# A change to a kernel

A Trainium2 kernel in Tile. Each change is traced through the code before it is run; then its result is given, and at the end why.

## The inputs

From the reference program:

~~~python
kernel_name = 'mk_decoder_postln_d1_seqx_r8_2ddfc9'
~~~

The reference program's inputs, by name, type and shape:

~~~text
x: float32 [16, 128, 256]
ctx_2048: float32 [16, 128, 256]
mask_Bx1xSxS_fk0: float32 [16, 1, 128, 128]
L0_attn_Wqkv: float32 [768, 256]
L0_attn_bqkv: float32 [768]
L0_attn_Wo: float32 [256, 256]
L0_attn_bo: float32 [256]
L0_xattn_Wq: float32 [256, 256]
L0_xattn_Wk: float32 [256, 256]
L0_xattn_Wv: float32 [256, 256]
L0_xattn_Wo: float32 [256, 256]
L0_xattn_gate: float32 [1, 32, 1, 1]
L0_ffn_wq: float32 [256, 2048]
L0_ffn_bq: float32 [2048]
L0_ffn_wk: float32 [256, 2048]
L0_ffn_bk: float32 [2048]
L0_ffn_wv: float32 [256, 2048]
L0_ffn_bv: float32 [2048]
L0_ffn_wo: float32 [2048, 256]
L0_ffn_bo: float32 [256]
L0_ffn_ln1_w: float32 [256]
L0_ffn_ln1_b: float32 [256]
L0_ffn_ln2_w: float32 [256]
L0_ffn_ln2_b: float32 [256]
L0_ffn_w_gate: float32 [256, 4]
L0_ffn_we1: float32 [4, 256, 256]
L0_ffn_be1: float32 [4, 256]
L0_ffn_we2: float32 [4, 256, 256]
L0_ffn_be2: float32 [4, 256]
~~~

## The kernel

This version passes the check below. Lines that stand in the diff are not repeated here, as marked.

~~~python
import math
from contextlib import ExitStack
import numpy as np
import concourse.bass as bass
import concourse.tile as tile
from concourse import mybir
from concourse._compat import with_exitstack
from concourse.masks import make_causal_mask, make_identity
F32 = mybir.dt.float32
AF = mybir.ActivationFunctionType
ALU = mybir.AluOpType
AX = mybir.AxisListType
PSUM = bass.MemoryType.PSUM
P = 128
B, T, C = 16, 128, 256
H1, D1 = 16, 16
H2, D2 = 32, 8
H3, D3 = 16, 128
E, I = 4, 256
FMIN = float(np.finfo(np.float32).min)
# ... lines 21 to 29 stand in the diff
    a = ap.unsqueeze(axis)
    shape = list(a.shape)
    shape[axis] = n
    return a.to_broadcast(shape)
@with_exitstack
def kernel_body(ctx, tc, ins, out):
    nc = tc.nc
    mm = nc.tensor.matmul
    tr = nc.tensor.transpose
    vec, act, pool = nc.vector, nc.scalar, nc.gpsimd
    const = ctx.enter_context(tc.tile_pool(name="const", bufs=1))
    unit = ctx.enter_context(tc.tile_pool(name="unit", bufs=1))
# ... lines 42 to 48 stand in the diff
        if src is not None:
            nc.sync.dma_start(out=t, in_=src)
        return t
    ident = ctile([P, P], "ident")
    make_identity(nc, ident)
    causal = ctile([P, P], "causal")
    make_causal_mask(nc, causal, mask_val=NEG)
    mhalf = ctile([P, 1], "mhalf")
    pool.memset(mhalf, -0.5)
# ... lines 58 to 64 stand in the diff
        mv = small.tile([P, 2], F32, tag="mv", name="mv")
        vec.bn_aggr(out=mv, in_=st)
        rs = small.tile([P, 1], F32, tag="rs", name="rs")
        pool.tensor_scalar(rs, mv[:, 1:2], EPS, None, ALU.add)
        pool.tensor_tensor(rs, rs, mhalf, ALU.pow)
        vec.tensor_scalar(o, y, mv[:, 0:1], rs, ALU.subtract, ALU.mult)
    def transpose_c(src, dst):
        ps = new_mm("tc")
        for c in range(2):
            tr(ps[:, c * P : (c + 1) * P], src[:, c * P : (c + 1) * P], ident)
        act.copy(dst, ps[:, 0:256].rearrange("p (c t) -> p c t", c=2))
    def heads8(s):
# ... lines 77 to 103 stand in the diff
        else:
            vec.tensor_copy(ps, pt)
# ... lines 106 to 116 stand in the diff
    w1 = ctile([P, 2, 3 * C], "w1", ins["w1qkvT"].rearrange("(c p) o -> p c o", p=P))
    bqkv = ctile([P, 3 * C], "bqkv", ins["b1qkv"].partition_broadcast(P))
    cs1 = ctile([P, D1], "cs1", ins["cos1"])
    sn1 = ctile([P, D1], "sn1", ins["sin1"])
    load(1)
    wo1 = ctile([P, 2, C], "wo1", ins["w1oT"].rearrange("(c p) o -> p c o", p=P))
    bo1 = ctile([P, C], "bo1", ins["b1o"].partition_broadcast(P))
    w2 = ctile([P, 2, 3 * C], "w2")
    for i, k in enumerate(("w2q", "w2k", "w2v")):
        nc.sync.dma_start(out=w2[:, :, i * C : (i + 1) * C], in_=ins[k].rearrange("(c p) o -> p c o", p=P))
    cs2 = ctile([P, D2], "cs2", ins["cos2"])
    sn2 = ctile([P, D2], "sn2", ins["sin2"])
# ... lines 129 to 154 stand in the diff
        uv = u.rearrange("p (h d) -> p h d", d=d)
# ... lines 156 to 175 stand in the diff
            mm(ps[:, 0 : hi - lo], lhsT=xT[:, c, :], rhs=w[:, c, lo:hi], start=c == 0, stop=c == 1)
        return ps
    def values(v, at, d, ps_view, bias=None):
        src = ps_view.rearrange("p (h d) -> p h d", d=d)
        if bias is None:
# ... lines 181 to 189 stand in the diff
        return pr.rearrange("p (h d) -> p h d", d=32)
    def batch(b, s):
        x, ct, mk = loaded.pop(b)
        pool.tensor_scalar(mk, mk, FMIN, None, ALU.max)
        xT = s2.tile([P, 2, T], F32, tag="cT", name="xT", bufs=2 * NS)
        transpose_c(x, xT)
        pool.tensor_tensor(x, x, bo1, ALU.add)
        ps = project(xT, w1, 0, 2 * C, "qk1")
        qkb = s2.tile([P, 2 * C], F32, tag="qkb", name="qkb1")
        vec.tensor_tensor(qkb, ps, bqkv[:, 0 : 2 * C], ALU.add)
# ... lines 200 to 227 stand in the diff
                    mm(
                        pv[32 * i : 32 * i + 32, g * P : (g + 1) * P],
# ... lines 230 to 236 stand in the diff
        yield
        oT = s2.tile([P, 2, T], F32, tag="cT", name="oT1", bufs=2 * NS)
        transpose_c(o, oT)
        ps = project(oT, wo1, 0, C, "y1")
        y = new_row("y1")
        vec.tensor_tensor(y, ps[:, 0:C], x, ALU.add)
# ... lines 243 to 253 stand in the diff
        ps = project(xT, w2, 0, 2 * C, "qk2")
        qkb = s2.tile([P, 2 * C], F32, tag="qkb", name="qkb2")
        act.copy(qkb, ps)
# ... lines 257 to 289 stand in the diff
            w = small.tile([P, 16, 2, D2], F32, tag="w2", name="w2", bufs=2)
            src = pr[:, :, 0 : 2 * D2 + 2].rearrange("p h (a d) -> p h a d", a=2)[:, :, :, 0:D2]
            vec.tensor_tensor(w, src, bc(r, 3, D2), ALU.mult)
            pool.tensor_tensor(
                o[:, c * P : (c + 1) * P].rearrange("p (h d) -> p h d", d=D2), w[:, :, 0, :], w[:, :, 1, :], ALU.add
# ... lines 295 to 316 stand in the diff
    x2, done = {}, set()
    def stream(s):
        for b in range(s, B, NS):
            if b + NS < B and b + NS not in loaded:
                load(b + NS)
            yield from batch(b, s)
    def cols(k, name, n):
        return ctile([P, n], name, ins[k])
    cs3 = cols("cos3", "cs3", T)
    sn3 = cols("sin3", "sn3", T)
    bq3, bk3, bv3 = (cols(k, k, H3) for k in ("b3q", "b3k", "b3v"))
    ln1w, ln1b, ln2w, ln2b = (cols(k, k, 2) for k in ("ln1w", "ln1b", "ln2w", "ln2b"))
    be1 = cols("be1", "be1", 2 * E)
    bo3 = ctile([P, C], "bo3", ins["b3o"].partition_broadcast(P))
    be2 = ctile([E, C], "be2", ins["be2"])
    wg = ctile([P, 2, E], "wg", ins["w_gate"].rearrange("(c p) e -> p c e", p=P))
    low = ctile([P, E, E], "low", ins["low"])
    upp = ctile([P, E, E], "upp", ins["upp"])
    def norm_transposed(hT, i, row, w, bias):
        xn = new_row("xn")
        normalize(xn, row)
        ps = new_mm("tn")
        for c in range(2):
            tr(ps[:, c * P : (c + 1) * P], xn[:, c * P : (c + 1) * P], ident)
            act.activation(
                hT[:, c, i * T : (i + 1) * T], ps[:, c * P : (c + 1) * P], AF.Identity,
                bias=bias[:, c : c + 1], scale=w[:, c : c + 1],
            )
    def tok(ap):
        return ap.rearrange("p (b t) -> p b t", t=T)
    def new_hT(name):
        return g2.tile([P, 2, 512], F32, tag="hT", name=name)
    def last_attention(bs):
        n = len(bs)
        N = n * T
        hp = 512 // N
        hT = new_hT("hT1")
        h1 = {}
        for i, b in enumerate(bs):
            norm_transposed(hT, i, x2[b], ln1w, ln1b)
            h1[b] = g2.tile([P, C], F32, tag="h1", name=f"h1_{b}", bufs=5)
            pool.tensor_tensor(h1[b], x2[b], bo3, ALU.add)
            yield
        wp, wop = {}, {}
        def load_pair(p):
            if p < H3 // 2:
                wp[p] = g2.tile([P, 3, 2, C], F32, tag="w3", name=f"w3_{p}")
                nc.sync.dma_start(out=wp[p], in_=ins["w3"][p])
        def rotated(hs, k, bias):
            ps = new_mm("qk3p")
            for j, h in enumerate(hs):
                for c in range(2):
                    mm(
# ... lines 370 to 376 stand in the diff
                vec.scalar_tensor_tensor(tok(r[:, at]), tok(ps[:, at]), bias[:, h : h + 1], bc(cs3, 1, n), ALU.add, ALU.mult)
                act.activation(sw[0:64, at], ps[64:128, at], AF.Identity, bias=bias[64:128, h : h + 1])
                act.activation(sw[64:128, at], ps[0:64, at], AF.Identity, bias=bias[0:64, h : h + 1])
# ... lines 380 to 386 stand in the diff
                    for c in range(2):
                        mm(
                            ps[:, i * C : (i + 1) * C],
# ... lines 390 to 414 stand in the diff
                for hh in range(4):
                    mm(ps[:, 0:C], lhsT=oT[hh][:, i * T : (i + 1) * T], rhs=wop[qd * 2 + hh // 2][:, hh % 2, :], start=hh == 0, stop=hh == 3)
                vec.tensor_tensor(h1[b], h1[b], ps[:, 0:C], ALU.add)
        load_pair(0)
# ... lines 419 to 449 stand in the diff
                yield
            if prev is not None:
                oTs += finish_unit(*prev)
                yield
                if len(oTs) == 4:
# ... lines 455 to 461 stand in the diff
            pool.tensor_tensor(x2[b], x2[b], h1[b], ALU.add)
            yield
        hT2[bs] = hT
    hT2 = {}
    def experts(bs):
        n = len(bs)
        N = n * T
        hT = hT2.pop(bs)
        we = {}
        def load_expert(e):
            if e < E:
                we[e] = g2.tile([P, 4, C], F32, tag="we", name=f"we_{e}")
                nc.sync.dma_start(out=we[e], in_=ins["we"][e])
        load_expert(0)
        load_expert(1)
        ps = new_mm("gate")
        for i in range(n):
            for c in range(2):
                mm(ps[:, i * E : (i + 1) * E], lhsT=hT[:, c, i * T : (i + 1) * T], rhs=wg[:, c, :], start=c == 0, stop=c == 1)
        def gt(name, shape=(P, n, E)):
            return small.tile(list(shape), F32, tag=name, name=name, bufs=2)
        def over_e(name, t, op):
            r = gt(name, (P, n))
            vec.tensor_reduce(r, t, AX.X, op)
            return r
        pr = gt("pr")
        lg = ps[:, 0 : n * E].rearrange("p (b e) -> p b e", e=E)
        m = over_e("gm", lg, ALU.max)
        vec.tensor_tensor(pr, lg, bc(m, 2, E), ALU.subtract)
        yield
        act.activation(pr, pr, AF.Exp)
        r = over_e("gs", pr, ALU.add)
        vec.reciprocal(r, r)
        vec.tensor_tensor(pr, pr, bc(r, 2, E), ALU.mult)
        yield
        ge = gt("ge", (P, n, E, E))
        gr = gt("gr", (P, n, E, E))
        pj, pe = bc(pr, 2, E), bc(pr, 3, E)
        vec.tensor_tensor(ge, pj, pe, ALU.is_ge)
        vec.tensor_tensor(gr, pj, pe, ALU.is_gt)
        flat = "p b e j -> p b (e j)"
        vec.tensor_tensor(ge.rearrange(flat), ge.rearrange(flat), bc(low.rearrange("p e j -> p (e j)"), 1, n), ALU.mult)
        vec.tensor_tensor(gr.rearrange(flat), gr.rearrange(flat), bc(upp.rearrange("p e j -> p (e j)"), 1, n), ALU.mult)
        vec.tensor_tensor(ge, ge, gr, ALU.add)
        comb = gt("comb")
        vec.tensor_reduce(comb, ge, AX.X, ALU.add)
        vec.tensor_scalar(comb, comb, 2.0, None, ALU.is_lt)
        m = over_e("gm", pr, ALU.max)
        vec.tensor_tensor(pr, pr, bc(m, 2, E), ALU.subtract)
        yield
        act.activation(pr, pr, AF.Exp)
        vec.tensor_tensor(comb, comb, pr, ALU.mult)
        r = over_e("gs", comb, ALU.add)
        vec.reciprocal(r, r)
        vec.tensor_tensor(comb, comb, bc(r, 2, E), ALU.mult)
        yield
        ps = new_mm("combT")
        for i in range(n):
            tr(ps[0:E, i * T : (i + 1) * T], comb[:, i, :], ident)
        combT = g2.tile([P, 512], F32, tag="sw", name="combT")
        act.copy(combT[0:E, 0:N], ps[0:E, 0:N])
        for i, b in enumerate(bs):
            ps = new_mm("be2p")
            mm(ps[:, 0:C], lhsT=combT[0:E, i * T : (i + 1) * T], rhs=be2, start=True, stop=True)
# ... lines 526 to 542 stand in the diff
        for b in bs:
            xo = new_row("xo")
            normalize(xo, x2[b])
            nc.sync.dma_start(out=out[b], in_=xo)
            yield
    groups, b = [], 0
    for n in GROUPS:
        groups.append(tuple(range(b, b + n)))
        b += n
    running = [stream(s) for s in range(NS)]
    def first_two():
        g = running.pop(0)
        if next(g, done) is not done:
            running.append(g)
# ... lines 557 to 578 stand in the diff
    def pair(ang, d):
        cos, sin = np.cos(ang).astype(f), np.sin(ang).astype(f)
        sin[:, : d // 2] *= -1
        return cos, sin
    pos = np.arange(1, T + 1, dtype=f)[:, None]
    theta = np.power(f(10000.0), -(f(2.0) ** np.arange(D1 // 2, dtype=f)) / f(D1)).astype(f)
    a1 = np.concatenate([pos * theta] * 2, -1)
    def angles(d):
        inv = (f(1.0) / f(10000.0) ** (np.arange(0, d, 2, dtype=f) / f(d))).astype(f)
        return np.concatenate([np.outer(np.arange(T, dtype=f), inv).astype(f)] * 2, -1)
    t = {}
    t["cos1"], t["sin1"] = pair(a1, D1)
    t["cos2"], t["sin2"] = pair(angles(D2), D2)
# ... lines 592 to 597 stand in the diff
def kernel(**inputs):
    import concourse.bacc as _bacc
    from concourse.bass_utils import run_bass_kernel_spmd as _run
    def a(k):
        return np.asarray(inputs[k])
    def by_part(v):
        return v.reshape(-1, P).T
    f = "L0_ffn_"
    arrays = {
        "x": a("x"),
        "ctxT": a("ctx_2048").transpose(0, 2, 1),
        "mask": a("mask_Bx1xSxS_fk0"),
        "w1qkvT": a("L0_attn_Wqkv").T,
        "b1qkv": a("L0_attn_bqkv"),
        "w1oT": a("L0_attn_Wo").T.reshape(2, 4, 2, D1, C).transpose(1, 0, 2, 3, 4).reshape(C, C),
        "b1o": a("L0_attn_bo"),
        "w2q": a("L0_xattn_Wq"),
        "w2k": a("L0_xattn_Wk"),
        "w2v": a("L0_xattn_Wv"),
        "w2o": a("L0_xattn_Wo"),
        "gate": a("L0_xattn_gate").reshape(H2),
        "b3q": by_part(a(f + "bq")),
        "b3k": by_part(a(f + "bk")),
        "w3": np.stack([a(f + k).reshape(2, P, 8, C).transpose(2, 1, 0, 3) for k in ("wq", "wk", "wv")], 2),
        "b3v": by_part(a(f + "bv")),
        "w3o": a(f + "wo").reshape(8, 2, P, C).transpose(0, 2, 1, 3),
        "b3o": a(f + "bo"),
        "ln1w": by_part(a(f + "ln1_w")),
        "ln1b": by_part(a(f + "ln1_b")),
        "ln2w": by_part(a(f + "ln2_w")),
        "ln2b": by_part(a(f + "ln2_b")),
        "w_gate": a(f + "w_gate"),
        "we": np.stack([a(f + k).reshape(E, 2, P, C) for k in ("we1", "we2")], 1).reshape(E, 4, P, C).transpose(0, 2, 1, 3),
        "be1": by_part(a(f + "be1").reshape(E * I)),
        "be2": a(f + "be2"),
        **_tables(),
    }
    nc = _bacc.Bacc("TRN2", target_bir_lowering=False, num_devices=1)
    sent, ins = {}, {}
    for k, v in arrays.items():
        v = np.ascontiguousarray(v)
        sent[f"in_{k}"] = v
        ins[k] = nc.dram_tensor(f"in_{k}", v.shape, mybir.dt.from_np(v.dtype), kind="ExternalInput").ap()
    out = nc.dram_tensor("out_0", (B, T, C), F32, kind="ExternalOutput").ap()
    with tile.TileContext(nc) as tc:
        kernel_body(tc, ins, out)
    r = _run(nc, [sent], core_ids=[0])
    return r.results[0]["out_0"]
~~~

## The check

Each version is built for the chip and then run in the instruction-level simulator with its race detector on. The run must end, and the outputs must be finite and agree with the reference within bounds. A version can fail by a data race, a semaphore race, a deadlock, NaN or inf, wrong values, a read of memory that it has not written, or a refusal by the build. The simulator fills memory that was never written with NaN and refuses most reads of bytes that still belong to an earlier tile. Tile gives a tile its slot at its first write; tiles of one tag take their slots in the order in which the code first writes them, while other ready work may be reordered; a deadlock over slots is found when the kernel is built. The race detector takes semaphore waits and drains, with what follows from them, as order. Queue order serves between TensorE's matmuls and transposes, except in the row-tile case below; on another engine it does not order a compute instruction's write after an earlier compute instruction's read, whatever the distance. It also counts as data races, when nothing orders them, two engines on one PSUM bank and 32-partition quadrant, reads included; two matmuls from different row tiles of one tiling mode into one bank and quadrant; and two Pool instructions in which different Q7 cores both read or both write the same 16 partitions, the cores being counted from each operand's start partition. A wait on an engine's compute instruction covers its earlier compute instructions. Most reads of SBUF or PSUM bytes last written under another tensor's name are refused, padding included.

## Change 1, to the kernel above

~~~diff
--- before.py
+++ after.py
@@ -21,9 +21,8 @@
 NEG = -1.0e30
 EPS = 1e-5
 NS = 2
-SC = 5
-PTS = 5
-PARTS = 28
+SC = 4
+PTS = 6
 GROUPS = (2, 4, 4, 4, 2)
 W2 = 2 * (D2 + 1)
 def bc(ap, axis, n):
@@ -42,7 +41,7 @@
     small = ctx.enter_context(tc.tile_pool(name="small", bufs=6))
     s2 = ctx.enter_context(tc.tile_pool(name="s2", bufs=NS))
     g2 = ctx.enter_context(tc.tile_pool(name="g2", bufs=2))
-    psS = ctx.enter_context(tc.tile_pool(name="psS", bufs=2, space=PSUM))
+    psS = ctx.enter_context(tc.tile_pool(name="psS", bufs=1, space=PSUM))
     psM = ctx.enter_context(tc.tile_pool(name="psM", bufs=4, space=PSUM))
     def ctile(shape, name, src=None):
         t = const.tile(shape, F32, tag=name, name=name)
@@ -58,7 +57,7 @@
     def new_mm(name):
         return psM.tile([P, 512], F32, tag="mm", name=name)
     def new_row(name):
-        return s2.tile([P, C], F32, tag="row", name=name, bufs=6)
+        return s2.tile([P, C], F32, tag="row", name=name, bufs=5)
     def normalize(o, y):
         st = small.tile([P, 6], F32, tag="st", name="st")
         vec.bn_stats(out=st, in_=y)
@@ -77,27 +76,24 @@
         return s.rearrange("p a (h k) -> p (a h) k", k=P)
     def new_sc(name):
         return unit.tile([P, 8, P], F32, tag="sc", name=name, bufs=SC)
-    def softmax_exp(S, mask, scale):
-        sc = new_sc("sc")
-        vec.scalar_tensor_tensor(sc, heads8(S), scale, bc(mask, 1, 8), ALU.mult, ALU.add)
+    def softmax_exp(sc, S, mask, scale):
+        n = sc.shape[1]
+        vec.scalar_tensor_tensor(sc, S, scale, bc(mask, 1, n), ALU.mult, ALU.add)
         mx = small.tile([P, 8], F32, tag="mx", name="mx")
-        vec.tensor_reduce(mx, sc, AX.X, ALU.max)
-        pool.tensor_tensor(sc, sc, bc(mx, 2, P), ALU.subtract)
+        vec.tensor_reduce(mx[:, 0:n], sc, AX.X, ALU.max)
+        pool.tensor_tensor(sc, sc, bc(mx[:, 0:n], 2, P), ALU.subtract)
         act.activation(sc, sc, AF.Exp)
-        return sc
-    def softmax_exp_plain(S, scale):
-        sc = new_sc("sca")
+    def softmax_exp_plain(sc, S, scale):
         mx = small.tile([P, 8], F32, tag="mx", name="mxa")
-        vec.tensor_reduce(mx, heads8(S), AX.X, ALU.max)
-        vec.tensor_tensor(sc, heads8(S), bc(mx, 2, P), ALU.subtract)
+        vec.tensor_reduce(mx, S, AX.X, ALU.max)
+        vec.tensor_tensor(sc, S, bc(mx, 2, P), ALU.subtract)
         act.activation(sc, sc, AF.Exp, scale=scale)
-        return sc
     def new_pts(name):
         return unit.tile([P, 512], F32, tag="pts", name=name, bufs=PTS)
-    def transposed4(sc, half, on_act):
+    def transposed4(sc, h0, on_act):
         pt = new_mm("pt")
         for i in range(4):
-            tr(pt[:, i * P : (i + 1) * P], sc[:, half * 4 + i, :], ident)
+            tr(pt[:, i * P : (i + 1) * P], sc[:, h0 + i, :], ident)
         ps = new_pts("pts")
         if on_act:
             act.copy(ps, pt)
@@ -106,11 +102,11 @@
         return ps
     loaded = {}
     def load(b):
-        x = s2.tile([P, C], F32, tag="x", name=f"x{b}", bufs=3)
+        x = s2.tile([P, C], F32, tag="x", name=f"x{b}")
         nc.sync.dma_start(out=x, in_=ins["x"][b])
-        ct = s2.tile([P, 2, T], F32, tag="ct", name=f"ct{b}", bufs=3)
+        ct = s2.tile([P, 2, T], F32, tag="ct", name=f"ct{b}")
         nc.sync.dma_start(out=ct, in_=ins["ctxT"][b].rearrange("(c p) t -> p c t", p=P))
-        mk = s2.tile([P, T], F32, tag="mk", name=f"mk{b}", bufs=3)
+        mk = s2.tile([P, T], F32, tag="mk", name=f"mk{b}")
         nc.sync.dma_start(out=mk, in_=ins["mask"][b, 0])
         loaded[b] = x, ct, mk
     load(0)
@@ -129,26 +125,18 @@
     wo2 = ctile([P, 2, C], "wo2", ins["w2o"].rearrange("(c p) o -> p c o", p=P))
     tg = ctile([P, H2], "tg", ins["gate"].partition_broadcast(P))
     act.activation(tg, tg, AF.Tanh)
+    mk1 = ctile([P, 2], "own1", ins["own1"])
+    mk2 = ctile([P, 4], "own2", ins["own2"])
     def by_head(v, nh, w):
         return v[:, 0 : nh * w].rearrange("p (h w) -> p h w", w=w)
-    kz1, kz2 = [], []
     va1, va2, ava2 = [], [], []
     for s in range(NS):
-        kz1.append(ctile([P, 2 * 272], f"kz1_{s}"))
-        kz2.append(ctile([P, 4 * 264], f"kz2_{s}"))
-        pool.memset(kz1[s], 0.0)
-        pool.memset(kz2[s], 0.0)
         for vs, nh, w, at in ((va1, H1, D1 + 1, D1), (va2, H2, W2, D2), (ava2, H2, W2, W2 - 1)):
             v = ctile([P, nh * w + 32 - w], f"va{len(vs)}_{nh}_{at}")
             pool.memset(v, 0.0)
             pool.memset(by_head(v, nh, w)[:, :, at : at + 1], 1.0)
             vs.append(v)
-    def diag(kz, nj, d):
-        v = kz.rearrange("p (j x) -> p j x", j=nj)[:, :, 0:C]
-        return v.rearrange("p j (g s) -> p j g s", s=32)[:, :, :, 0:d]
-    def by_block(ap, nj, d):
-        return ap.rearrange("p (g j d) -> p j g d", j=nj, d=d)
-    def rope(qkb, nh, d, cs, sn, q_out, k_out, nj):
+    def rope(qkb, nh, d, cs, sn):
         hf = d // 2
         u = s2.tile([P, 2 * C], F32, tag="ru", name="ru")
         v = qkb.rearrange("p (h d) -> p h d", d=d)
@@ -156,20 +144,9 @@
         pool.tensor_tensor(uv[:, :, 0:hf], v[:, :, hf:d], bc(sn[:, 0:hf], 1, 2 * nh), ALU.mult)
         pool.tensor_tensor(uv[:, :, hf:d], v[:, :, 0:hf], bc(sn[:, hf:d], 1, 2 * nh), ALU.mult)
         vec.tensor_tensor(v, v, bc(cs, 1, 2 * nh), ALU.mult)
-        vec.tensor_tensor(q_out, qkb[:, 0:C], u[:, 0:C], ALU.add)
-        vec.tensor_tensor(k_out, by_block(qkb[:, C:], nj, d), by_block(u[:, C:], nj, d), ALU.add)
-    def key_blocks(kz, nj, kb):
-        per = 4 // nj
-        ps = None
-        for c in range(2):
-            if c % per == 0:
-                ps = new_mm("kb")
-            for j in range(nj):
-                at = ((c % per) * nj + j) * P
-                tr(ps[:, at : at + P], kz[:, j * C + c * P : j * C + (c + 1) * P], ident)
-            if c % per == per - 1:
-                dst = kb[:, c - per + 1 : c + 1, 0 : nj * P]
-                act.copy(dst, ps.rearrange("p (c x) -> p c x", c=per))
+        vec.tensor_tensor(qkb, qkb, u, ALU.add)
+    def turned(ps, at, src, c0):
+        tr(ps[:, at : at + P], src[:, c0 : c0 + P], ident)
     def project(xT, w, lo, hi, name):
         ps = new_mm(name)
         for c in range(2):
@@ -181,9 +158,7 @@
             act.copy(v[:, :, at : at + d], src)
         else:
             vec.tensor_tensor(v[:, :, at : at + d], src, bias.rearrange("p (h d) -> p h d", d=d), ALU.add)
-    def to_rows(pv):
-        un = new_pts("un")
-        act.copy(un, pv)
+    def to_rows(un):
         pr = new_mm("pr")
         for g in range(4):
             tr(pr[:, g * P : (g + 1) * P], un[:, g * P : (g + 1) * P], ident)
@@ -200,28 +175,35 @@
         ps = project(xT, w1, 2 * C, 3 * C, "v1")
         values(by_head(va1[s], H1, D1 + 1), 0, D1, ps[:, 0:C], bqkv[:, 2 * C :])
         yield
-        qr = new_row("qr1")
-        rope(qkb, H1, D1, cs1, sn1, qr, diag(kz1[s], 2, D1), 2)
-        qT = s2.tile([P, 2, T], F32, tag="qT", name="qT1")
-        transpose_c(qr, qT)
-        kb = s2.tile([P, 2, 512], F32, tag="kb", name="kb1", bufs=3)
-        key_blocks(kz1[s], 2, kb)
+        rope(qkb, H1, D1, cs1, sn1)
+        ps = new_mm("qkT1")
+        for i in range(4):
+            turned(ps, i * P, qkb, i * P)
+        qT = s2.tile([P, 4, T], F32, tag="qT", name="qT1")
+        act.copy(qT[:, 0:2, :], ps[:, 0:256].rearrange("p (c t) -> p c t", c=2))
+        kb = s2.tile([P, 2, 4, T], F32, tag="kb", name="kb1", bufs=3)
+        vec.tensor_tensor(
+            kb[:, :, 0:2, :], bc(ps[:, 256:512].rearrange("p (c t) -> p c t", c=2), 2, 2), bc(bc(mk1, 1, 2), 3, T), ALU.mult
+        )
         yield
         o = new_row("o1")
-        Ss = [psS.tile([P, 2, 512], F32, tag="S", name="S1") for _ in range(2)]
+        S = psS.tile([P, 4, 4, P], F32, tag="S", name="S1")
         for c in range(2):
             for rg in range(4):
                 r0 = 32 * rg
                 mm(
-                    Ss[rg // 2][:, rg % 2, c * 256 : (c + 1) * 256],
-                    lhsT=qT[r0 : r0 + 32, c, :], rhs=kb[r0 : r0 + 32, c, 0:256], start=True, stop=True,
+                    S[:, rg, 2 * c : 2 * c + 2, :],
+                    lhsT=qT[r0 : r0 + 32, c, :], rhs=kb[r0 : r0 + 32, c, 0:2, :], start=True, stop=True,
                 )
-        todo = [softmax_exp(S, causal, 1.0 / math.sqrt(D1)) for S in Ss]
+        todo = []
+        for gp in range(2):
+            todo.append(new_sc("sc1"))
+            softmax_exp(todo[gp], S[:, 2 * gp : 2 * gp + 2].rearrange("p a h k -> p (a h) k"), causal, 1.0 / math.sqrt(D1))
         yield
         pv = new_mm("pv1")
         for gp, sc in enumerate(todo):
             for gi in range(2):
-                pts = transposed4(sc, gi, True)
+                pts = transposed4(sc, gi * 4, True)
                 g = 2 * gp + gi
                 for i in range(4):
                     h = (i // 2) * 8 + g * 2 + i % 2
@@ -230,7 +212,9 @@
                         lhsT=va1[s][:, h * (D1 + 1) : h * (D1 + 1) + 32], rhs=pts[:, i * P : (i + 1) * P], start=True, stop=True,
                     )
             yield
-        pr = to_rows(pv)
+        un = new_pts("un1")
+        act.copy(un, pv)
+        pr = to_rows(un)
         r = small.tile([P, H1], F32, tag="r", name="r1")
         vec.reciprocal(r, pr[:, :, D1])
         vec.tensor_tensor(o.rearrange("p (h d) -> p h d", d=D1), pr[:, :, 0:D1], bc(r, 2, D1), ALU.mult)
@@ -243,11 +227,21 @@
         x1 = s2.tile([P, C], F32, tag="x1", name="x1")
         normalize(x1, y)
         yield
-        akb = s2.tile([P, 2, 512], F32, tag="kb", name="akb", bufs=3)
-        ps = project(ct, w2, C, 3 * C, "kv2a")
-        act.copy(diag(kz2[s], 4, D2), by_block(ps[:, 0:C], 4, D2))
-        values(by_head(ava2[s], H2, W2), D2 + 1, D2, ps[:, C:])
-        key_blocks(kz2[s], 4, akb)
+        ps = project(ct, w2, 2 * C, 3 * C, "v2a")
+        values(by_head(ava2[s], H2, W2), D2 + 1, D2, ps[:, 0:C])
+        ps = new_mm("k2a")
+        for c in range(2):
+            for kc in range(2):
+                for hf in range(2):
+                    w0 = C + c * P + hf * 64
+                    mm(
+                        ps[64 - 64 * hf : 128 - 64 * hf, c * P : (c + 1) * P],
+                        lhsT=w2[:, kc, w0 : w0 + 64], rhs=ct[:, kc, :], start=kc == 0, stop=kc == 1,
+                    )
+        akT = s2.tile([P, 2, T], F32, tag="cT", name="akT", bufs=2 * NS)
+        act.copy(akT, ps[:, 0:C].rearrange("p (c t) -> p c t", c=2))
+        akb = s2.tile([P, 2, 4, T], F32, tag="kb", name="akb", bufs=3)
+        pool.tensor_tensor(akb, bc(akT, 2, 4), bc(bc(mk2, 1, 2), 3, T), ALU.mult)
         yield
         xT = s2.tile([P, 2, T], F32, tag="cT", name="x1T", bufs=2 * NS)
         transpose_c(x1, xT)
@@ -257,33 +251,43 @@
         ps = project(xT, w2, 2 * C, 3 * C, "v2")
         values(by_head(va2[s], H2, W2), 0, D2, ps[:, 0:C])
         yield
-        qr = new_row("qr2")
-        rope(qkb, H2, D2, cs2, sn2, qr, diag(kz2[s], 4, D2), 4)
-        qT = s2.tile([P, 2, T], F32, tag="qT", name="qT2")
-        transpose_c(qr, qT)
-        kb = s2.tile([P, 2, 512], F32, tag="kb", name="kb2", bufs=3)
-        key_blocks(kz2[s], 4, kb)
+        rope(qkb, H2, D2, cs2, sn2)
+        ps = new_mm("qT2p")
+        for c in range(2):
+            turned(ps, c * P, qkb, c * P)
+            for hf in range(2):
+                tr(ps[64 - 64 * hf : 128 - 64 * hf, (2 + c) * P : (3 + c) * P], qkb[:, c * P + hf * 64 : c * P + hf * 64 + 64], ident)
+        qT = s2.tile([P, 4, T], F32, tag="qT", name="qT2")
+        act.copy(qT, ps.rearrange("p (c t) -> p c t", c=4))
+        ps = new_mm("kT2p")
+        for c in range(2):
+            turned(ps, c * P, qkb, C + c * P)
+        kb = s2.tile([P, 2, 4, T], F32, tag="kb", name="kb2", bufs=3)
+        for c in range(2):
+            vec.tensor_tensor(kb[:, c], bc(ps[:, c * P : (c + 1) * P], 1, 4), bc(mk2, 2, T), ALU.mult)
         yield
         o = new_row("o2")
-        def scores2(c, gp, keys):
-            S = psS.tile([P, 2, 512], F32, tag="S", name="S2")
-            for gi in range(2):
-                r0 = 32 * (2 * gp + gi)
-                mm(S[:, gi, :], lhsT=qT[r0 : r0 + 32, c, :], rhs=keys[r0 : r0 + 32, c, :], start=True, stop=True)
-            return S
-        def weigh2(pv, c, gp, sc, sca):
+        def scores2(c, gp):
+            S = psS.tile([P, 4, 4, P], F32, tag="S", name="S2")
+            for a in range(2):
+                for gi in range(2):
+                    r0 = 32 * (2 * (gp ^ a) + gi)
+                    mm(S[:, 2 * a + gi], lhsT=qT[r0 : r0 + 32, c + 2 * a, :], rhs=(kb, akb)[a][r0 : r0 + 32, c], start=True, stop=True)
+            return [S[:, 2 * a : 2 * a + 2].rearrange("p a h k -> p (a h) k") for a in range(2)]
+        def weigh2(un, c, gp, sc, sca):
+            pv = new_mm("pv2")
             for half in range(2):
-                g = gp * 2 + half
-                both = [(transposed4(e, half, half == 0 or e is sc), v) for e, v in ((sc, va2[s]), (sca, ava2[s]))]
+                both = [(transposed4(e, half * 4, True), v) for e, v in ((sc, va2[s]), (sca, ava2[s]))]
                 for a, (pts, v) in enumerate(both):
                     for i in range(4):
-                        h0 = (c * 16 + g * 4 + i) * W2
+                        h0 = (c * 16 + gp * 8 + half * 4 + i) * W2
                         mm(
-                            pv[32 * i : 32 * i + 32, g * P : (g + 1) * P],
+                            pv[32 * i : 32 * i + 32, half * P : (half + 1) * P],
                             lhsT=v[:, h0 : h0 + 32], rhs=pts[:, i * P : (i + 1) * P], start=a == 0, stop=a == 1,
                         )
-        def finish2(c, pv):
-            pr = to_rows(pv)
+            act.copy(un[:, gp * C : (gp + 1) * C], pv[:, 0:C])
+        def finish2(c, un):
+            pr = to_rows(un)
             r = small.tile([P, 16, 2], F32, tag="r2", name="r2")
             vec.reciprocal(r, pr[:, :, D2 : 2 * D2 + 2 : D2 + 1])
             vec.tensor_tensor(r[:, :, 1], r[:, :, 1], tg[:, c * 16 : c * 16 + 16], ALU.mult)
@@ -295,22 +299,24 @@
             )
         sc2 = 1.0 / math.sqrt(D2)
         for c in range(2):
-            pv = new_mm("pv2")
+            un = unit.tile([P, 512], F32, tag="un", name="un2", bufs=NS)
             for gp in range(2):
-                sc = softmax_exp(scores2(c, gp, kb), mk, sc2)
+                S, Sa = scores2(c, gp)
+                sc = new_sc("sc2")
+                softmax_exp(sc, S, mk, sc2)
+                sca = new_sc("sca2")
+                softmax_exp_plain(sca, Sa, sc2)
                 yield
-                sca = softmax_exp_plain(scores2(c, gp, akb), sc2)
+                weigh2(un, c, gp, sc, sca)
                 yield
-                weigh2(pv, c, gp, sc, sca)
-                yield
-            finish2(c, pv)
+            finish2(c, un)
             yield
         oT = s2.tile([P, 2, T], F32, tag="cT", name="oT2", bufs=2 * NS)
         transpose_c(o, oT)
         ps = project(oT, wo2, 0, C, "y2")
         y = new_row("y2")
         vec.tensor_tensor(y, ps[:, 0:C], x1, ALU.add)
-        x2[b] = g2.tile([P, C], F32, tag="x2", name=f"x2_{b}", bufs=11)
+        x2[b] = g2.tile([P, C], F32, tag="x2", name=f"x2_{b}", bufs=10)
         normalize(x2[b], y)
         done.add(b)
         yield
@@ -370,7 +376,7 @@
                         ps[:, j * N : (j + 1) * N],
                         lhsT=wp[h // 2][:, k, c, (h % 2) * P : (h % 2 + 1) * P], rhs=hT[:, c, 0:N], start=c == 0, stop=c == 1,
                     )
-            r = g2.tile([P, 512], F32, tag="qk3", name="qk3", bufs=5)
+            r = g2.tile([P, 512], F32, tag="qk3", name="qk3", bufs=6)
             sw = g2.tile([P, 512], F32, tag="sw", name="sw")
             for j, h in enumerate(hs):
                 at = slice(j * N, (j + 1) * N)
@@ -380,7 +386,8 @@
             pool.tensor_tensor(tok(sw), tok(sw), bc(sn3, 1, 4), ALU.mult)
             vec.tensor_tensor(r, r, sw, ALU.add)
             return r
-        def values3(v, p):
+        def values3(p):
+            v = g2.tile([P, 4, C], F32, tag="v3", name="v3")
             for i0 in range(0, n, 2):
                 ps = new_mm("v3p")
                 for i in range(2):
@@ -390,25 +397,23 @@
                             lhsT=hT[:, c, (i0 + i) * T : (i0 + i + 1) * T], rhs=wp[p][:, 2, c, :], start=c == 0, stop=c == 1,
                         )
                 act.copy(v[:, i0 : i0 + 2, :], ps.rearrange("p (i x) -> p i x", i=2))
-        def finish_unit(hs, sc, vs):
-            oT = []
-            for p in sorted(vs):
+            return v
+        def finish_unit(hs, sc, v):
+            if hs[0] % 2 == 0:
+                p = hs[0] // 2
                 wop[p] = g2.tile([P, 2, C], F32, tag="wo3", name=f"wo3_{p}", bufs=3)
                 nc.sync.dma_start(out=wop[p], in_=ins["w3o"][p])
-            for half in range(2):
-                part = hs[half * hp : (half + 1) * hp]
-                pts = transposed4(sc, half, half == 0)
-                ps = new_mm("o3")
-                for j, h in enumerate(part):
-                    for i in range(n):
-                        t = slice((j * n + i) * T, (j * n + i + 1) * T)
-                        mm(ps[:, t], lhsT=vs[h // 2][:, i, (h % 2) * P : (h % 2 + 1) * P], rhs=pts[:, t], start=True, stop=True)
-                o = g2.tile([P, 512], F32, tag="oT3", name="oT3", bufs=5)
-                for j, h in enumerate(part):
-                    at = slice(j * N, (j + 1) * N)
-                    act.activation(o[:, at], ps[:, at], AF.Identity, bias=bv3[:, h : h + 1])
-                    oT.append(o[:, at])
-            return oT
+            pts = transposed4(sc, 0, hs[0] % 2 == 0)
+            ps = new_mm("o3")
+            for j, h in enumerate(hs):
+                for i in range(n):
+                    t = slice((j * n + i) * T, (j * n + i + 1) * T)
+                    mm(ps[:, t], lhsT=v[:, i, (h % 2) * P : (h % 2 + 1) * P], rhs=pts[:, t], start=True, stop=True)
+            o = g2.tile([P, 512], F32, tag="oT3", name="oT3", bufs=5)
+            for j, h in enumerate(hs):
+                at = slice(j * N, (j + 1) * N)
+                act.activation(o[:, at], ps[:, at], AF.Identity, bias=bv3[:, h : h + 1])
+            return [o[:, j * N : (j + 1) * N] for j in range(hp)]
         def finish_quad(qd, oT):
             for i, b in enumerate(bs):
                 ps = new_mm("y3")
@@ -419,31 +424,23 @@
         load_pair(1)
         prev = None
         oTs = []
-        hu = 2 * hp
-        for u in range(H3 // hu + 1):
-            if u < H3 // hu:
-                hs = list(range(u * hu, (u + 1) * hu))
-                qk = []
-                vs = {}
-                v3 = g2.tile([P, 8, P], F32, tag="v3", name="v3")
-                for half in range(2):
-                    part = hs[half * hp : (half + 1) * hp]
-                    qk.append((rotated(part, 0, bq3), rotated(part, 1, bk3)))
-                    yield
-                    for h in part:
-                        if h % 2 == 1:
-                            at = len(vs) * 2 * n
-                            vs[h // 2] = v3[:, at : at + 2 * n, :].rearrange("p (i x) t -> p i (x t)", i=n)
-                            values3(vs[h // 2], h // 2)
-                            load_pair(h // 2 + 2)
-                            yield
-                S = psS.tile([P, 2, 512], F32, tag="S", name="S3")
-                for half, (q, k) in enumerate(qk):
-                    for i in range(4):
-                        t = slice(i * T, (i + 1) * T)
-                        mm(S[:, half, t], lhsT=q[:, t], rhs=k[:, t], start=True, stop=True)
-                sc = softmax_exp(S, causal, 1.0 / math.sqrt(D3))
-                sm = small.tile([P, 8], F32, tag="sm", name="sm")
+        v = None
+        for u in range(H3 // hp + 1):
+            if u < H3 // hp:
+                hs = list(range(u * hp, (u + 1) * hp))
+                q, k = rotated(hs, 0, bq3), rotated(hs, 1, bk3)
+                yield
+                if hs[0] % 2 == 0:
+                    v = values3(hs[0] // 2)
+                if hs[-1] % 2 == 1:
+                    load_pair(hs[-1] // 2 + 2)
+                S = new_mm("S3")
+                for i in range(4):
+                    t = slice(i * T, (i + 1) * T)
+                    mm(S[:, t], lhsT=q[:, t], rhs=k[:, t], start=True, stop=True)
+                sc = unit.tile([P, 4, P], F32, tag="sc3", name="sc3", bufs=5)
+                softmax_exp(sc, tok(S), causal, 1.0 / math.sqrt(D3))
+                sm = small.tile([P, 4], F32, tag="sm", name="sm")
                 vec.tensor_reduce(sm, sc, AX.X, ALU.add)
                 vec.reciprocal(sm, sm)
                 pool.tensor_tensor(sc, sc, bc(sm, 2, P), ALU.mult)
@@ -455,7 +452,7 @@
                     finish_quad(prev[0][0] // 4, oTs)
                     oTs = []
                     yield
-            prev = hs, sc, vs
+            prev = hs, sc, v
         hT = new_hT("hT2")
         for i, b in enumerate(bs):
             norm_transposed(hT, i, h1[b], ln2w, ln2b)
@@ -526,17 +523,18 @@
             vec.tensor_tensor(x2[b], x2[b], ps[:, 0:C], ALU.add)
         yield
         for e in range(E):
-            hm = new_sc("hm").rearrange("p a t -> p (a t)").rearrange("p (i t) -> p i t", i=2)
+            hm = []
             for ic in range(2):
+                hm.append(unit.tile([P, 512], F32, tag="sc3", name="hm", bufs=5))
                 ps = new_mm("hmp")
                 for c in range(2):
                     mm(ps[:, 0:N], lhsT=we[e][:, c, ic * P : (ic + 1) * P], rhs=hT[:, c, 0:N], start=c == 0, stop=c == 1)
-                act.activation(hm[:, ic, 0:N], ps[:, 0:N], AF.Gelu, bias=be1[:, e * 2 + ic : e * 2 + ic + 1])
+                act.activation(hm[ic][:, 0:N], ps[:, 0:N], AF.Gelu, bias=be1[:, e * 2 + ic : e * 2 + ic + 1])
             yield
             for i, b in enumerate(bs):
                 ps = new_mm("eo")
                 for ic in range(2):
-                    mm(ps[:, 0:C], lhsT=hm[:, ic, i * T : (i + 1) * T], rhs=we[e][:, 2 + ic, :], start=ic == 0, stop=ic == 1)
+                    mm(ps[:, 0:C], lhsT=hm[ic][:, i * T : (i + 1) * T], rhs=we[e][:, 2 + ic, :], start=ic == 0, stop=ic == 1)
                 vec.scalar_tensor_tensor(x2[b], ps[:, 0:C], comb[:, i, e : e + 1], x2[b], ALU.mult, ALU.add)
             load_expert(e + 2)
             yield
@@ -557,22 +555,17 @@
     for _ in range(14):
         next(running[0])
     for k in range(len(groups) + 2):
+        while k < len(groups) and not done.issuperset(groups[k]):
+            first_two()
         rest = []
         if 0 <= k - 1 < len(groups):
-            bs = groups[k - 1]
-            rest.append([last_attention(bs), 2 * len(bs) + (64 if len(bs) == 4 else 48), 0])
+            rest.append(last_attention(groups[k - 1]))
         if 0 <= k - 2 < len(groups):
-            rest.append([experts(groups[k - 2]), 16, 0])
-        total = len(groups[k]) * PARTS if k < len(groups) else 64
-        at = 0
-        while rest or (k < len(groups) and not done.issuperset(groups[k])):
-            if k < len(groups) and not done.issuperset(groups[k]):
-                first_two()
-            at += 1
-            for r in list(rest):
-                while r in rest and r[2] * total < at * r[1]:
-                    r[2] += 1
-                    if next(r[0], done) is done:
+            rest.append(experts(groups[k - 2]))
+        while rest:
+            for r, times in zip(list(rest), (3, 1)):
+                for _ in range(times):
+                    if r in rest and next(r, done) is done:
                         rest.remove(r)
 def _tables():
     f = np.float32
@@ -592,6 +585,8 @@
     cos, sin = pair(angles(D3), D3)
     t["cos3"], t["sin3"] = np.ascontiguousarray(cos.T), np.ascontiguousarray(sin.T)
     e, j = np.arange(E)[:, None], np.arange(E)[None, :]
+    for k, d in (("own1", D1), ("own2", D2)):
+        t[k] = (np.arange(P)[:, None] % 32 // d == np.arange(32 // d)).astype(f)
     t["low"] = np.broadcast_to((j < e).astype(f), (P, E, E)).copy()
     t["upp"] = np.broadcast_to((j > e).astype(f), (P, E, E)).copy()
     return t
~~~

### Trace

1. The diff, in order.
- Constants: `SC = 4`, `PTS = 6`, `PARTS` gone.
- `psS` goes to `bufs=1`; `row` to 5.
- `softmax_exp`, `softmax_exp_plain` and `transposed4` take views and offsets.
- `x`, `ct`, `mk` drop from 3 slots to 2.
- `kz1`, `kz2`, `diag`, `key_blocks` go; `mk1`, `mk2` arrive from `own1`, `own2`.
- `rope` adds in place; keys become transpose times mask. `qT` is [P,4,T], `kb` is [P,2,4,T] with `bufs=3`.
- The `S` tile becomes [P,4,4,P]. In cross attention one tile holds both branches, and the yields change.
- `un2` gets its own tag and `pv2` is evacuated per `gp`.
- `x2` has 10 slots, `qk3` 6. `last_attention` works per half unit with `S3` in tag `mm` and `sc3` with `bufs=5`. `hm` becomes two tiles.
- The main loop interleaves differently.

2. PSUM space. `S` has 4*4*128*4 = 8192 bytes per partition, 4 banks in 1 slot. `psM` has 4 slots of 2 KiB, 4 banks. The sum is 8, exactly the number of banks.

3. Do row tiles share a bank? In layer 1, `S[:, rg, 2 * c : 2 * c + 2, :]` puts row tile `32*rg` in bank `rg`, both trips of `c` from the same row tile. In `scores2` each bank `2*a+gi` gets one matmul of 4*128 = 512 columns. Reusing the tile waits for the Vector reads. No two row tiles meet.

4. Is head order kept? Layer 1: bank `rg`, block `2c+j` holds head `8c+2rg+j`. The consumer uses `h = (i // 2) * 8 + g * 2 + i % 2` with i = 2c+j, g = rg. It matches. `own1` is one where p%32//16 equals j, so the other head of the row tile is zeroed.
Layer 2: block i of row group g is head 16c+4g+i, and `h0` uses `c * 16 + gp * 8 + half * 4 + i` with g = 2gp+half. It matches too.

5. Are the swapped halves right? For hf=0 the output is partitions 64..127, for hf=1 it is 0..63, in both `k2a` and the transposes into chunks 2 and 3. With gp=0, a=1, gi=0: r0 = 32*(2*1+0) = 64, which holds features 0..31. For gp=1, gi=1: r0 = 32, which holds features 96..127. In `k2a` the hf groups lie in different quadrants, and c=1 starts only after the c=0 group has ended, so the Trainium skill's PSUM rule about two open groups in one bank and quadrant is kept.

6. Operands. `akb` is made by Pool from `akT`, an SBUF tile filled by `act.copy`. The PSUM readings of `ps` for `kb` are on Vector, one PSUM input each. `kb1` fills blocks 0:2 and only 0:2 is read; `qT1` fills chunks 0:2 and only those are read. No unwritten bytes are read here.

7. Slots need the order of the two streams. Segments of `batch`, by the yield that ends them: 1 projection; 2 `kb1`; 3 layer 1 scores; 4, 5 weights; 6 `o`; 7 `x1`; 8 `akb`; 9 projection 2; 10 `kb2`; then per c: scores, weigh, scores, weigh, finish, thus 11..15 and 16..20; 21 the end. Scores stand in segments 11, 13, 16 and 18. The period is 21.

8. Starting offset. `for _ in range(14): next(running[0])` takes stream 0, called A, through segment 14. `first_two` pops, advances one segment and appends. So the order is A15, B1, A16, B2, ..., A21, B7, then A's next batch: A'1, B8, A'2, B9, A'3, B10, ..., A'10, B17, A'11, B18. At k=0 the `while` runs until batches 0 and 1 are done, that is until B21, so these segments are all reached with no attention group between them.

9. `mk` with 2 slots: can `load(2)` block stream A? It waits for `mk0`, last read in A18. A18 needs nothing of batch 2, and `load(3)` waits similarly for B18. By itself this only delays the loads. Batch 2's `mk` becomes available before A'1 needs it.

10. Tag `kb`, 3 slots, first writes in order: A `kb1`, `akb`, `kb2`; B `kb1` (B2); B `akb` (B8); A' `kb1` (A'2); B `kb2` (B10); A' `akb` (A'8); A' `kb2` (A'10). At B2 the live ones are A's `akb` and `kb2` plus B's `kb1`: three, which fits. A's pair ends at A18. A' `kb1` is last read in A'3, so its slot serves a later tile.
At A'10 the live ones are B `akb`, B `kb2` and A' `akb`. All three slots are taken. A' `kb2` is a fourth.

11. When does one of the three come free? B's `akb` and `kb2` are both read by `rhs=(kb, akb)[a][r0 : r0 + 32, c]`, in every `scores2` call, the last being c=1, gp=1 in B18. A' `akb` is read only from A'11 on. So A' `kb2` cannot be written until the matmuls of B18, or those of A', have run.

12. Could reordering bring B18 forward? Its scores need a new `S`. Tag `S` has one slot and its tiles are first written in code order: B16's `S`, then A'11's `S`, then B18's `S`. (A'9 and A'10 write none.) The first write of A'11's `S` is the a=0 matmul, whose `rhs` is `kb`, that is A' `kb2`. So:
- A' `kb2` waits for a slot freed by B18's matmuls;
- B18's `S` waits for its turn after A'11's `S`;
- A'11's `S` waits for A' `kb2`.
The cycle closes, and A' `akb` cannot break it, since its reads lie in A'11 and later.

13. Does the same count convict the earlier code? There a cross attention trip had three yields per `gp`, period 25, with B 11 segments ahead of A'. A'10 meets B21, where `scores2(c, gp, kb)` makes the last read of B's `kb2`, while the `akb` read is in B22. B21 stands before A'11, so its `S` comes earlier in the tag order and frees a `kb` slot. There is no cycle. The new code joins both reads in segment 18 and shortens the period to 21, which places that segment after A'11.

14. Remaining places, briefly. `row`: `o1`, `y1`, `o2`, `y2` of two streams stay within 5. `sc` holds two tiles per stream, 4 slots. `last_attention` writes v3 as [P,4,C] and reads `v[:, i, ...]` for i below n. For n=2, `hs` has two heads; for n=4, one, with `v` kept from the even head. `hm` takes `sc3` tiles of [P,512], the size of [P,4,P]. Nothing there comes before the cycle in batch 2.

15. Weighing. Values, banks and operand placement hold up. The slot cycle between tags `kb` and `S` needs no timing: it follows from the code order of first writes in batch 2 of stream 0 against batch 1 of stream 1. The forecast is a deadlock over slots, found while the kernel is built.

Verdict before the run: it deadlocks (chance of passing: 6 in 100).

### Result

The version deadlocked.

~~~text
DeadlockException: Deadlock detected!
Tile w3_2_3410 (needed by I-3411, InstDMACopy from kernel.py::370) is waiting for a slot of tag 'w3' of pool 'g2' (bufs=2); all of that tag's slots are held by w3_0_3369, w3_1_3371.
Tile wo3_3_3706 (needed by I-3707, InstDMACopy from kernel.py::405) is waiting for a slot of tag 'wo3' of pool 'g2' (bufs=3); all of that tag's slots are held by wo3_0_3481, wo3_1_3552, wo3_2_3635.
Tile we_2_6390 (needed by I-6391, InstDMACopy from kernel.py::471) is waiting for a slot of tag 'we' of pool 'g2' (bufs=2); all of that tag's slots are held by we_0_5965, we_1_5967.
Tile mk3_501 (needed by I-502, InstDMACopy from kernel.py::110) is waiting for a slot of tag 'mk' of pool 's2' (bufs=2); all of that tag's slots are held by mk1_106, mk2_181.
Tile x5_1447 (needed by I-1448, InstDMACopy from kernel.py::106) is waiting for a slot of tag 'x' of pool 's2' (bufs=2); all of that tag's slots are held by x3_497, x4_784.
Tile ct5_1449 (needed by I-1450, InstDMACopy from kernel.py::108) is waiting for a slot of tag 'ct' of pool 's2' (bufs=2); all of that tag's slots are held by ct3_499, ct4_786.
Tile kb2_1169 (needed by I-1170, InstTensorTensor from kernel.py::267) is waiting for a slot of tag 'kb' of pool 's2' (bufs=3); all of that tag's slots are held by akb_1108, akb_821, kb2_890.
If the tiles on a line above must be live at the same time, raise bufs= for their tag or give some of them another tag.
  line 637, in kernel: with tile.TileContext(nc) as tc:
~~~

## Trying a fix

Steps 10 to 12 found it: kb2_1169 is their fourth tile, and akb_821, kb2_890 and akb_1108 hold tag `kb`. A stagger fitting period 21 must separate the two streams' pairs; `range(14)` suited period 25. Raising `bufs` instead costs 4096 bytes per partition.

~~~diff
--- before.py
+++ after.py
@@ -553,5 +553,5 @@
         if next(g, done) is not done:
             running.append(g)
-    for _ in range(14):
+    for _ in range(10):
         next(running[0])
     for k in range(len(groups) + 2):
~~~

With 10 segments of lead, B8 follows A18 and A'8 follows B18, so one stream's `akb` and `kb2` meet at most the other's `kb1`: three tiles, three slots. No memory is added. The risk is tag `x2`: batches 2 to 13 make twelve tiles for ten slots, so x2_12 waits for later-coded `experts`. Nothing before that depends on x2_12, so a pass is likely. Chance of passing: 80 in 100.

The patched version was refused by the build.

~~~text
DOES NOT COMPILE: (Matmult: I-347)Source Kernel "kernel:"File "kernel.py",line 259 [INTERNAL_ERROR] [NCC_IBIR151] PSUM partition on transpose matrix multiplication outputs must be 0, got partition 64 instead!
[cut]
~~~

### A second try, on top of the first

The first fault is gone: no slot deadlock is reported, and the verifier, which the build reaches only after slots are settled, now shows a fault that it hid. Its message, cut at the end, says that a transpose's PSUM output must start at partition 0, not 64. Line 259 is the `tr` of the half-swap: `ps[64 - 64 * hf : 128 - 64 * hf, ...]` starts at 64 for `hf` = 0. Change 1 brought that line in. One repair makes the same turn by an instruction allowed at partition 64. A plain matmul with `ident` as `rhs` gives `qkb` transposed, and the printed `pv` products already write off partition 0. The other printed transposes, `turned` and `combT` included, start at 0; `k2a` uses plain matmuls.

~~~diff
--- before.py
+++ after.py
@@ -257,5 +257,8 @@
             turned(ps, c * P, qkb, c * P)
             for hf in range(2):
-                tr(ps[64 - 64 * hf : 128 - 64 * hf, (2 + c) * P : (3 + c) * P], qkb[:, c * P + hf * 64 : c * P + hf * 64 + 64], ident)
+                mm(
+                    ps[64 - 64 * hf : 128 - 64 * hf, (2 + c) * P : (3 + c) * P],
+                    lhsT=qkb[:, c * P + hf * 64 : c * P + hf * 64 + 64], rhs=ident, start=True, stop=True,
+                )
         qT = s2.tile([P, 4, T], F32, tag="qT", name="qT2")
         act.copy(qT, ps.rearrange("p (c t) -> p c t", c=4))
~~~

The plain matmul computes the same 64 by 128 block and is no transpose, so the partition rule no longer applies. Each is a complete group in its own columns, so clearing bits in the shared bank loses nothing, and all use the full 128 rows. The risks are a second refusal hidden behind the first, such as `k2a` at partition 64, and a race or wrong value, since no version with change 1 has yet run. A pass stays more likely. Chance of passing: 77 in 100.

The patched version passed the check.

The run confirms both mends together: with a lead of 10 neither the slots nor the verifier stops the build, and the outputs agree with the reference; the patched version was not run on a chip. Both faults are cured, with the new key path kept. Given up are the lead of 14 and the transpose form of the four half-swap products, of which only the two with `hf` = 0 start at partition 64. The two products of one `c` share their columns, against the second try's wording; they lie in different quadrants, and each is complete in one matmul, so its conclusion stands. The first try's "must" is too strict as well: the two pairs may overlap, as step 13 shows for the earlier code, and this cycle is already gone when B18 is coded before A'11, which a lead of 13 would also give; that lead was not run. A fourth `kb` slot is another place, its room in SBUF untested.

## Why change 1 failed

The rule that decides the deadlock is the check's statement that tiles of one tag are first written in code order: a slot is lost to a cycle when the instruction that frees it must first write a tile queued behind the waiter's dependents. Before the change, the longer batch and the separate read of `akb` kept the freeing reads ahead.

The second fault has a rule of its own, given by the verifier's message: the PSUM output of a transpose like the one at line 259, float32 here, must start at partition 0. A plain matmul may start elsewhere, as `k2a` and the `pv` products do. Before the change the printed transposes all wrote from partition 0.

The trace in hindsight. Steps 10 to 12 decided the first result. The recounts hold: 21 segments now and 25 before, 8 PSUM banks, A'10 before B17 and A'11 before B18.

The result settles step 9's remark on `load(3)`: `mk3_501` does wait behind `mk1_106`, whose last read is also in B18.

Step 5 has the layout of the swapped halves right, but it passed the transposes into partitions 64..127 without asking whether a transpose may write there. Step 15's claim that operand placement holds up is therefore false: the verifier refused line 259. The deadlock hid this, because it stopped the build earlier. The pass of the patched version bears out the head order of step 4 and the feature order of step 5.

To carry over. When a change alters the yields or the lead of interleaved streams, merges reads, or cuts the slots of a tag, recount the live tiles of each shared tag at the new offset. Then check whether the instruction that frees a slot must first write a tile queued behind one that needs that slot. Check also where each new float32 transpose starts in PSUM: right data at a partition other than 0 is still refused.
